# A change to a kernel

A Trainium2 kernel in Tile. Each change is traced through the code before it is run; then its result is given, and at the end why.

## The inputs

From the reference program:

~~~python
kernel_name = 'mk_seq_postln_d1_jaxref_r4_a786d5'
_drawn_inputs = setup_inputs
def setup_inputs(seed: int=0):
    np.random.seed(seed)
    _w = jnp.asarray
    def _L0_attn_setup():
        import jax, jax.numpy as jnp
        import numpy as np
        B, N, E, H = (2, 512, 256, 16)
        D = E // H
        LN_EPS = 1e-05
        key = jax.random.key(seed)
        k1, k2 = jax.random.split(key)
        x = jax.random.normal(k1, (B, N, E), dtype=jnp.float32)
        gamma = jnp.ones((E,), dtype=jnp.float32)
        beta = jnp.zeros((E,), dtype=jnp.float32)
        w_qkv = jax.random.normal(k2, (3 * E, E), dtype=jnp.float32) * E ** (-0.5)
        return {'x': x, 'gamma': gamma, 'beta': beta, 'w_qkv': w_qkv}
    _L0_attn_in = _L0_attn_setup()
    def _L0_ffn_setup():
        import jax, jax.numpy as jnp
        import numpy as np
        D_IN, D_HID = (256, 1024)
        def _ternary(key, shape):
            return jax.random.randint(key, shape, -1, 2).astype(jnp.float32)
        def _tlin(x, w, s):
            return jnp.einsum('bsi,oi->bso', x, w) * s
        key = jax.random.key(seed)
        ks = jax.random.split(key, 12)
        inv = lambda fan: 1.0 / np.sqrt(fan).astype(np.float32)
        return {'x': jax.random.normal(ks[0], (4, 512, D_IN), dtype=jnp.float32), 'w1_w': _ternary(ks[1], (D_HID, D_IN)), 'w1_s': jax.random.uniform(ks[2], (D_HID,), dtype=jnp.float32) * inv(D_IN), 'w2_w': _ternary(ks[3], (D_HID, D_IN)), 'w2_s': jax.random.uniform(ks[4], (D_HID,), dtype=jnp.float32) * inv(D_IN), 'h1_w': _ternary(ks[5], (D_HID, D_HID)), 'h1_s': jax.random.uniform(ks[6], (D_HID,), dtype=jnp.float32) * inv(D_HID), 'h2_w': _ternary(ks[7], (D_HID, D_HID)), 'h2_s': jax.random.uniform(ks[8], (D_HID,), dtype=jnp.float32) * inv(D_HID), 'w3_w': _ternary(ks[9], (D_IN, D_HID)), 'w3_s': jax.random.uniform(ks[10], (D_IN,), dtype=jnp.float32) * inv(D_HID)}
    _L0_ffn_in = _L0_ffn_setup()
    _d = {'L0_attn_x': _L0_attn_in['x'], 'L0_attn_gamma': _L0_attn_in['gamma'], 'L0_attn_beta': _L0_attn_in['beta'], 'L0_attn_w_qkv': _L0_attn_in['w_qkv'], 'L0_ffn_w1_w': _L0_ffn_in['w1_w'], 'L0_ffn_w1_s': _L0_ffn_in['w1_s'], 'L0_ffn_w2_w': _L0_ffn_in['w2_w'], 'L0_ffn_w2_s': _L0_ffn_in['w2_s'], 'L0_ffn_h1_w': _L0_ffn_in['h1_w'], 'L0_ffn_h1_s': _L0_ffn_in['h1_s'], 'L0_ffn_h2_w': _L0_ffn_in['h2_w'], 'L0_ffn_h2_s': _L0_ffn_in['h2_s'], 'L0_ffn_w3_w': _L0_ffn_in['w3_w'], 'L0_ffn_w3_s': _L0_ffn_in['w3_s']}
    _x0 = _d['L0_attn_x']
    _d['L0_attn_x'] = jax.random.normal(jax.random.fold_in(jax.random.key(seed), 1), (1, 4096, 256), dtype=_x0.dtype)
    del _x0
    return _d
def setup_inputs(seed=0):
    import zlib
    import numpy as np
    out = dict(_drawn_inputs(seed))
    spreads = {'L0_attn_gamma': (1.0, 0.2), 'L0_attn_beta': (0.0, 0.1)}
    factors = {'L0_ffn_w1_w': 8.0,
     'L0_ffn_w1_s': 8.0,
     'L0_ffn_w2_w': 8.0,
     'L0_ffn_w2_s': 8.0,
     'L0_ffn_h1_w': 8.0,
     'L0_ffn_h1_s': 8.0,
     'L0_ffn_h2_w': 8.0,
     'L0_ffn_h2_s': 8.0,
     'L0_ffn_w3_w': 8.0,
     'L0_ffn_w3_s': 8.0}
    for name, (base, spread) in spreads.items():
        noise = np.random.default_rng([zlib.crc32(name.encode()), seed]).standard_normal(out[name].shape)
        drawn = base * np.exp(spread * noise) if base else spread * noise
        out[name] = jnp.asarray(drawn.astype(out[name].dtype))
    for name, factor in factors.items():
        out[name] = (out[name] * factor).astype(out[name].dtype)
    return out
~~~

## The kernel

This version passes the check below. Parts that the changes do not touch are left out, as marked.

~~~python
from contextlib import ExitStack, contextmanager
import concourse.bass as bass
import concourse.tile as tile
from concourse import mybir
from concourse.masks import make_identity
F32 = mybir.dt.float32
FR = mybir.dt.float32r
AF = mybir.ActivationFunctionType
ALU = mybir.AluOpType
AX = mybir.AxisListType
PSUM = bass.MemoryType.PSUM
DRAM = bass.MemoryType.DRAM
N, E, H, D = 4096, 256, 16, 16
HID = 1024
HALF = 512
# ... lines 16 to 21 stand in the diff
QB = 4
EXTRA = 5.0
HOLD = 5
# ... lines 25 to 32 stand in the diff
TRANSPOSE = 0.14
BLOCK = 84.0
NEG = -3e38
WEIGHTS = (("w1T", 2, HID), ("w2T", 2, HID), ("h1T", 8, HID), ("h2T", 8, HID), ("w3T", 8, E))
def tokens(ap):
    return ap.rearrange("(t p) e -> p t e", p=P)
class Layer:
    def __init__(self, tc, a):
        self.tc, self.nc, self.a = tc, tc.nc, a
# ... lines 42 to 51 stand in the diff
        block = self.nc.cur_bb.bb
        start = len(block.instructions)
        yield
        last = {}
        for i in block.instructions[start:]:
            if i.engine in engines:
                if i.engine in last:
                    self.after(i, last[i.engine])
                last[i.engine] = i.name
    def chain(self, key):
        inst = self.nc.cur_bb.bb.instructions[-1]
# ... lines 63 to 68 stand in the diff
            dram = self.pool(ctx, "dram", space=DRAM)
            cst = self.pool(ctx, "cst")
            self.small = self.pool(ctx, "small", 4)
            self.qaug = [dram.tile([H, 48, B], F32, name=f"qaug{b}") for b in range(NB)]
            self.kaug = [dram.tile([H, KR, B], F32, name=f"kaug{b}") for b in range(NB)]
            self.vaug = [dram.tile([NQ, P, 4, 4, D + 1], F32, name=f"vaug{b}") for b in range(NB)]
            self.attn = [dram.tile([B, E], F32, name=f"attn{b}") for b in range(NB)]
            self.ident = cst.tile([P, P], F32, name="ident")
            make_identity(nc, self.ident)
            self.mhalf = cst.tile([P, 4], F32, name="mhalf")
            nc.gpsimd.memset(self.mhalf, -0.5)
            self.wbad = cst.tile([P, 22], F32, name="wbad")
            self.wseq = (
                [("glu", g, 0) for g in range(4)]
                + [(n, g, k) for n in ("h1T", "h2T") for g in range(4) for k in range(2)]
                + [("w3T", 0, k) for k in range(2)]
            )
            self.sc = {}
            for n in ("w1_s", "w2_s", "h1_s", "h2_s"):
                self.sc[n] = cst.tile([P, 8], F32, name=n)
            self.w1_half = cst.tile([P, 8], F32, name="w1_half")
            self.s3 = cst.tile([P, E], F32, name="s3")
            with ExitStack() as fctx, self.in_order(mybir.EngineType.PE):
                self.layer(fctx)
            bad = self.verdict(cst)
            with tc.If(bad > 0), ExitStack() as gctx:
                self.general(gctx)
    def scales(self):
        for n, t in self.sc.items():
            self.nc.sync.dma_start(t, self.a[n].rearrange("(c p) -> p c", p=P))
        self.nc.gpsimd.tensor_scalar(self.w1_half, self.sc["w1_s"], 0.5, None, ALU.mult)
        s3 = self.a["w3_s"].rearrange("(o f) -> o f", o=1)
        self.nc.sync.dma_start(self.s3, s3.broadcast_to([P, E]))
    def layernorm(self, dst, src):
        nc, small = self.nc, self.small
        mv = small.tile([P, 4, 2], F32, name="mv")
        for t in range(4):
            st = small.tile([P, 6], F32, name="st")
            nc.vector.bn_stats(st, src[:, t])
            nc.vector.bn_aggr(mv[:, t], st)
        ve = small.tile([P, 4], F32, name="ve")
        nc.gpsimd.tensor_scalar(ve, mv[:, :, 1], EPS, None, ALU.add)
        rs = small.tile([P, 4], F32, name="rs")
        nc.gpsimd.tensor_tensor(rs, ve, self.mhalf, ALU.pow)
        mr = small.tile([P, 4], F32, name="mr")
        nc.vector.scalar_tensor_tensor(mr, mv[:, :, 0], -1.0, rs, ALU.mult, ALU.mult)
# ... lines 115 to 121 stand in the diff
            xb = wk.tile([P, 4, E], F32, name="xb")
            nc.sync.dma_start(xb, tokens(a["x"][b * B : (b + 1) * B]))
            self.layernorm(xb, xb)
            return xb
# ... lines 126 to 132 stand in the diff
                    xn[:, c], tp, AF.Identity, bias=bet[:, c : c + 1], scale=gam[:, c : c + 1]
                )
                yield 4 * TRANSPOSE, True
            xh = wk.tile([P, 2, B], FR, name="xh")
            nc.vector.tensor_copy(xh, xn)
            xl = wk.tile([P, 2, B], FR, name="xl")
            nc.vector.tensor_tensor(xl, xn, xh.bitcast(F32), ALU.subtract)
            parts[b] = xh, xl
        w = one.tile([P, 2, 3 * E], F32, name="wqkv")
# ... lines 142 to 146 left out
        parts = {}
        with self.tc.high_priority():
            xb = norm(0)
            yield from front(0, xb)
        xb = norm(1)
        wh = one.tile([P, 2, 3 * E], FR, name="wh")
        nc.vector.tensor_copy(wh, w)
        wl = one.tile([P, 2, 3 * E], FR, name="wl")
# ... lines 155 to 157 left out
        vst = [one.tile([P, NQ, 4, 4, D + 1], F32, name=f"vst{i}") for i in range(2)]
        for v in vst:
            nc.gpsimd.memset(v, 1.0)
        for b in range(NB):
# ... lines 162 to 173 stand in the diff
                nc.vector.tensor_tensor(kl, kp, kh.bitcast(F32), ALU.subtract)
                for g, i in enumerate(order):
                    for T in range(2):
# ... lines 177 to 183 stand in the diff
                        yield from front(b + 1, xb)
# ... lines 185 to 203 stand in the diff
        ctx = actx
        one = self.pool(ctx, "a1")
        small = self.pool(ctx, "as", 3)
        mk = self.pool(ctx, "mk", 2)
        sk = self.pool(ctx, "sk", 2)
# ... lines 209 to 215 stand in the diff
        self.tail = False
        self.ahead = 0.0
        finished = set()
        queue = list(ORDER[:-1])
        slots = [None] * SLOTS
        turn = 0
        project = self.projections(pctx)
        def piece():
            nonlocal project, turn
            if project:
                for x in project:
                    return x
                project = None
                pctx.close()
                self.feed_pools(fctx)
            for _ in range(SLOTS):
                if not slots[turn] and queue and queue[0] in finished:
                    slots[turn] = self.feed(queue.pop(0), turn)
                if slots[turn]:
# ... lines 235 to 261 stand in the diff
        tri = one.tile([P, P], FR, name="tri")
        nc.vector.tensor_copy(tri, tri_f)
        opsum = ps.tile([P, B], F32, name="opsum")
        nc.vector.memset(opsum, 0.0)
        self.scales()
        steps = [(qb, qd) for qb in ORDER for qd in range(NQ)]
        order = {
            "m": [(qb, qd, kb) for qb, qd in steps for kb in range(qb + 1)],
            "s": [(qb, qd, kb) for qb, qd in steps for kb in [qb] + list(range(qb))],
        }
        loaded, tiles = {"m": 0, "s": 0}, {}
        def fetch(kind, key):
            seq = order[kind]
            j = seq.index(key)
            while loaded[kind] < min(j + 2, len(seq)) and seq[loaded[kind]][2] <= self.projected:
                qb, qd, kb = nxt = seq[loaded[kind]]
                kt = (mk if kind == "m" else sk).tile([P, 2, B], FR, name=kind + "k")
# ... lines 279 to 285 stand in the diff
                    vt = sk.tile([P, 4, 4, D + 1], F32, name="vk")
                    nc.sync.dma_start(
                        vt.rearrange("p t h d -> p (t h d)"), self.vaug[kb][qd].rearrange("p t h d -> p (t h d)")
                    )
                tiles[kind, nxt] = kt, vt
                loaded[kind] += 1
# ... lines 292 to 302 stand in the diff
            for kb in range(qb + 1):
                kt, _ = fetch("m", (qb, qd, kb))
# ... lines 305 to 366 stand in the diff
            for j in range(4):
                nc.tensor.matmul(
                    opsum[32 * j : 32 * j + D + 1, lo:], vt[:, t, j], pt[j // 2][:, j % 2, lo:],
                    start=first, stop=last,
                )
            if not last:
                return
# ... lines 374 to 380 stand in the diff
                rl = small.tile([P, 4, 4], F32, name="rl")
                nc.vector.reciprocal(rl, trv[:, :, :, D])
                ao = wk.tile([P, 4, 4, D], F32, name="ao")
                nc.vector.tensor_tensor(ao, trv[:, :, :, 0:D], rl.unsqueeze(3).to_broadcast([P, 4, 4, D]), ALU.mult)
                nc.sync.dma_start(
                    tokens(self.attn[qb][:, qd * 64 : (qd + 1) * 64]), ao.rearrange("p t j d -> p t (j d)")
# ... lines 387 to 412 stand in the diff
                extra = min(EXTRA, 0.8 * size[i])
                lead = size[i] + extra
                yield False
# ... lines 416 to 483 stand in the diff
        for _ in self.feed(ORDER[-1], 0):
            pass
    def feed_pools(self, ctx):
        self.fw = [self.pool(ctx, f"fw{i}", 3, side="right") for i in range(SLOTS)]
        self.fa = self.pool(ctx, "fa", 4, side="right")
        self.fk = self.pool(ctx, "fk", side="right")
        self.ft = self.pool(ctx, "ft", 2, side="right")
        self.wtiles = [[], []]
    def weights(self, slot, n):
        while len(self.wtiles[slot]) < min(n, len(self.wseq)):
            wt = self.fw[slot].tile([P, 4, 256], FR, name="wt")
            for dst, src in self.sources(len(self.wtiles[slot]), wt):
                self.nc.gpsimd.dma_start(dst, src)
            self.wtiles[slot].append(wt)
        return self.wtiles[slot]
    def start(self, b, slot):
        nc, fk = self.nc, self.fk
        x1 = fk.tile([P, 4, E], F32, name=f"x1{slot}")
        nc.sync.dma_start(x1, tokens(self.a["x"][b * B : (b + 1) * B]))
        at = fk.tile([P, 4, E], F32, name="at")
        nc.sync.dma_start(at, tokens(self.attn[b]))
        nc.gpsimd.tensor_tensor(at, x1, at, ALU.add)
        self.layernorm(x1, at)
        return x1
    def sources(self, j, wt):
        n, g, k = self.wseq[j]
        cols = slice(256 * g, 256 * (g + 1))
        view = lambda name: self.a[name].rearrange("(k p) c -> p k c", p=P)
        if n == "glu":
            return [(wt[:, 2 * i : 2 * i + 2], view(("w1T", "w2T")[i])[:, :, cols]) for i in range(2)]
        return [(wt, view(n)[:, 4 * k : 4 * k + 4, cols])]
    def inspect(self, j, wt):
        nc = self.nc
        raw = self.traw.tile([P, 4, 256], F32, name="raw")
        for dst, src in self.sources(j, raw):
            nc.sync.dma_start(dst, src)
        nc.vector.scalar_tensor_tensor(
            raw, raw, 1.0, wt.bitcast(F32), ALU.mult, ALU.not_equal, accum_out=self.wbad[:, j : j + 1]
        )
# ... lines 523 to 532 stand in the diff
        def pause(n):
            until = self.clock + n
            while self.clock < until and not self.tail:
                yield None, True
        def split(src, hi, lo):
            eng = nc.vector if self.tail else nc.gpsimd
            eng.tensor_copy(hi, src)
            eng.tensor_tensor(lo, src, hi.bitcast(F32), ALU.subtract)
        def pair(pool=None):
# ... lines 542 to 611 stand in the diff
                    self.chain("table")
                self.hold = HOLD
                self.ahead += HOLD / 2
                h = [pair(), pair()]
# ... lines 616 to 639 stand in the diff
        nc.gpsimd.tensor_tensor(ys, ys, x1, ALU.add)
        self.layernorm(ys, ys)
        nc.sync.dma_start(tokens(a["out"][b * B : (b + 1) * B]), ys)
    def general(self, ctx):
        nc, a, sc = self.nc, self.a, self.sc
        fk = self.fk = self.pool(ctx, "fkg")
        fw = self.pool(ctx, "fwg")
        hp = self.pool(ctx, "hpg", 16)
        tmp = self.pool(ctx, "tmpg", 3)
        ps = self.pool(ctx, "fpsg", 8, space=PSUM)
        w = []
        for name, kc, cols in WEIGHTS:
            w.append(fw.tile([P, kc, cols], F32, name=name))
            nc.sync.dma_start(w[-1], a[name].rearrange("(k p) c -> p k c", p=P))
        w1, w2, h1, h2, w3 = w
        bank = lambda: ps.tile([P, B], F32, name="bank")
        def product(wt, c, parts):
            out = bank()
            for k, v in enumerate(parts):
                nc.tensor.matmul(out, wt[:, k, c * P : (c + 1) * P], v, start=k == 0, stop=k == len(parts) - 1)
            return out
        for b in range(NB):
            x1 = self.start(b, 0)
            xt = fk.tile([P, 2, B], F32, name="xt")
            for c in range(2):
                tp = bank()
                for t in range(4):
                    nc.tensor.transpose(tp[:, t * P : (t + 1) * P], x1[:, t, c * P : (c + 1) * P], self.ident)
# ... lines 668 to 670 left out
            for c in range(8):
# ... lines 672 to 674 left out
                h.append(hp.tile([P, B], F32, name="h"))
                nc.vector.scalar_tensor_tensor(h[-1], s2, sc["w2_s"][:, c : c + 1], g, ALU.mult, ALU.mult)
            for wt, sn in ((h1, "h1_s"), (h2, "h2_s")):
                parts, h = h, []
                for c in range(8):
                    s = product(wt, c, parts)
                    h.append(hp.tile([P, B], F32, name="h"))
                    nc.scalar.activation(h[-1], s, AF.Gelu, scale=sc[sn][:, c : c + 1])
            ys = fk.tile([P, 4, E], F32, name="ys")
            for u in range(2):
                yp = bank().rearrange("p (t e) -> p t e", e=E)
# ... lines 686 to 695 left out
    def verdict(self, cst):
        nc = self.nc
        with ExitStack() as ctx:
            ps = self.pool(ctx, "vps", space=PSUM)
            bad = cst.tile([P, 1], F32, name="bad")
            nc.vector.tensor_reduce(bad, self.wbad, AX.X, ALU.add)
            one = cst.tile([P, 1], F32, name="one")
# ... lines 703 to 710 left out
def kernel(**inputs):
# ... lines 712 to 727 left out
    aps = {
        k[:-3]: nc.dram_tensor(k, v.shape, mybir.dt.from_np(v.dtype), kind="ExternalInput").ap()
        for k, v in arrays.items()
    }
    aps["out"] = nc.dram_tensor("out", (N, E), F32, kind="ExternalOutput").ap()
# ... lines 733 to 736 left out
~~~

## The check

Each version is built for the chip and then run in the instruction-level simulator with its race detector on. The run must end, and the outputs must be finite and agree with the reference within bounds. A version can fail by a data race, a semaphore race, a deadlock, NaN or inf, wrong values, a read of memory that it has not written, or a refusal by the build. The simulator fills memory that was never written with NaN and refuses most reads of bytes that still belong to an earlier tile. Tile gives a tile its slot at its first write; tiles of one tag take their slots in the order in which the code first writes them, while other ready work may be reordered; a deadlock over slots is found when the kernel is built. The race detector takes semaphore waits and drains, with what follows from them, as order. Queue order serves between TensorE's matmuls and transposes, except in the row-tile case below; on another engine it does not order a compute instruction's write after an earlier compute instruction's read, whatever the distance. It also counts as data races, when nothing orders them, two engines on one PSUM bank and 32-partition quadrant, reads included; two matmuls from different row tiles of one tiling mode into one bank and quadrant; and two Pool instructions in which different Q7 cores both read or both write the same 16 partitions, the cores being counted from each operand's start partition. A wait on an engine's compute instruction covers its earlier compute instructions. Most reads of SBUF or PSUM bytes last written under another tensor's name are refused, padding included.

## Change 1, to the kernel above

~~~diff
--- before.py
+++ after.py
@@ -16,6 +16,7 @@
 EPS = 1e-5
 P = 128
 B = 512
+KH = P // 2
 NB = N // B
 NQ = H // 4
 KR = 50
@@ -25,8 +26,9 @@
 BACK = 0.06
 PB = 7
 SLOTS = 2
-ROW = 3
-EARLY = 2.0
+LAG = 3
+MOST = 3
+SLACK = 2.0
 ORDER = (0, 1, 3, 4, 5, 6, 7, 2)
 FIRST = 2
 MM = 0.233
@@ -42,10 +44,9 @@
         self.last = {}
     def pool(self, ctx, name, bufs=1, **kw):
         return ctx.enter_context(self.tc.tile_pool(name=name, bufs=bufs, reuse_waits="tile", **kw))
-    def after(self, inst, name):
+    def after(self, inst, name, kind=mybir.DependencyClass.NoSync):
         self.tc.add_manual_dep(
-            inst, name, mybir.DependencyInfo(mybir.DependencyClass.NoSync, mybir.DependencyReason.DATA),
-            reason="in order",
+            inst, name, mybir.DependencyInfo(kind, mybir.DependencyReason.DATA), reason="in order"
         )
     @contextmanager
     def in_order(self, *engines):
@@ -63,6 +64,42 @@
         if key in self.last:
             self.after(inst, self.last[key])
         self.last[key] = inst.name
+    def duo(self):
+        return self.ps.tile([P, 2, B], F32, name="f", tag="f", bufs=4 if self.plain else 1)
+    def single(self):
+        if self.plain:
+            return self.duo()[:, 0]
+        return self.ps.tile([P, B], F32, name="s", tag="s", bufs=5)
+    def free(self):
+        while self.clock < self.taken and not self.plain:
+            yield None, True
+    def products2(self, outs, ops, cost, whole=False):
+        n = len(ops[0])
+        if self.plain or whole:
+            i = 0
+            for out, op in zip(outs, ops):
+                for j, (w, x) in enumerate(op):
+                    self.nc.tensor.matmul(out, w, x, start=j == 0, stop=j == n - 1)
+                    i += 1
+                    if i % 8 == 0 or i == 2 * n:
+                        yield cost * ((i - 1) % 8 + 1), True
+            return
+        for turn in range(2):
+            self.midway = turn == 1
+            while turn and (self.guard is None or self.apart < 3):
+                yield None, True
+            for j in range(n):
+                for e in range(2):
+                    rows = slice(P // 2 * e, P // 2 * (e + 1))
+                    w, x = ops[e ^ turn][j]
+                    self.nc.tensor.matmul(
+                        outs[e ^ turn], w[rows], x[rows], start=turn == j == 0, stop=turn == 1 and j == n - 1
+                    )
+                    if turn and not j and not e:
+                        self.after(self.nc.cur_bb.bb.instructions[-1], self.guard, mybir.DependencyClass.Sync)
+                self.guard = None
+                self.midway = turn == 0 or j < n - 1
+                yield cost, j == n - 1
     def run(self):
         tc, nc, a = self.tc, self.nc, self.a
         with ExitStack() as ctx:
@@ -115,7 +152,7 @@
         for t in range(4):
             nc.scalar.activation(dst[:, t], src[:, t], AF.Identity, bias=mr[:, t : t + 1], scale=rs[:, t : t + 1])
     def projections(self, ctx):
-        nc, a, ps = self.nc, self.a, self.ps
+        nc, a = self.nc, self.a
         one = self.pool(ctx, "p1", side="right")
         wk = self.pool(ctx, "pw", 2, side="right")
         def norm(b):
@@ -126,7 +163,7 @@
         def front(b, xb):
             xn = wk.tile([P, 2, B], F32, name="xn", bufs=1)
             for c in range(2):
-                tp = ps.tile([P, B], F32, name="m", tag="m")
+                tp = self.single()
                 for t in range(4):
                     nc.tensor.transpose(tp[:, t * P : (t + 1) * P], xb[:, t, c * P : (c + 1) * P], self.ident)
                 nc.scalar.activation(
@@ -162,12 +199,14 @@
             xh, xl = parts.pop(b)
             prods = [(wh, xh, c) for c in range(2)] + [(wl, xh, c) for c in range(2)] + [(wh, xl, c) for c in range(2)]
             for off, dst, order in ((E, self.kaug, (0, 0, 1)), (0, self.qaug, (0, 1, 0))):
-                kp = ps.tile([P, 2, B], F32, name="s", tag="s", bufs=3)
-                for T in range(2):
-                    for n, (wp, xp, c) in enumerate(prods):
-                        nc.tensor.matmul(
-                            kp[:, T], wp[:, c, off + T * P : off + (T + 1) * P], xp[:, c], start=n == 0, stop=n == 5
-                        )
+                yield from self.free()
+                kp = self.duo()
+                yield from self.products2(
+                    [kp[:, T] for T in range(2)],
+                    [[(wp[:, c, off + T * P : off + (T + 1) * P], xp[:, c]) for wp, xp, c in prods] for T in range(2)],
+                    MM,
+                )
+                self.taken = self.clock + 4
                 kh = wk.tile([P, 2, B], FR, name="kh")
                 nc.scalar.copy(kh, kp)
                 kl = wk.tile([P, 2, B], FR, name="kl")
@@ -177,7 +216,6 @@
                         (nc.scalar if b == 0 and i == 0 else nc.sync).dma_start(
                             dst[b][8 * T : 8 * T + 8, 16 * g : 16 * g + 16, :], (kh, kl)[i][:, T].bitcast(F32)
                         )
-                yield 12 * MM, True
                 if dst is self.kaug:
                     nc.sync.dma_start(self.kaug[b][:, 48:KR, :], ones)
                     if b + 1 < NB:
@@ -185,19 +223,23 @@
                         if b + 2 < NB:
                             xb = norm(b + 2)
             v = vst[b % 2]
-            vps = ps.tile([P, 4, E], F32, name="s", tag="s", bufs=3)
-            for t in range(4):
-                for n, (wp, xp, c) in enumerate(prods):
-                    nc.tensor.matmul(
-                        vps[:, t], xp[:, c, t * P : (t + 1) * P], wp[:, c, 2 * E :], start=n == 0, stop=n == 5
-                    )
+            yield from self.free()
+            vps = self.duo().rearrange("p u (t e) -> p (u t) e", e=E)
+            for t in range(2):
+                yield from self.products2(
+                    [vps[:, u] for u in (t, t + 2)],
+                    [[(xp[:, c, u * P : (u + 1) * P], wp[:, c, 2 * E :]) for wp, xp, c in prods] for u in (t, t + 2)],
+                    MM / 2,
+                )
+            self.taken = self.clock + 3
             for t in range(4):
                 nc.scalar.copy(v[:, :, t, :, 0:D], vps[:, t].rearrange("p (q h d) -> p q h d", q=NQ, d=D))
             nc.sync.dma_start(
                 self.vaug[b].rearrange("q p t h d -> p q (t h d)"), v.rearrange("p q t h d -> p q (t h d)")
             )
             self.projected = b
-            yield 12 * MM, True
+            if self.plain:
+                yield 0.0, True
     def layer(self, ctx):
         nc = self.nc
         actx, pctx, fctx = ExitStack(), ExitStack(), ctx
@@ -209,7 +251,13 @@
         qp = self.pool(ctx, "qp", QB)
         pp = self.pool(ctx, "pp", PB)
         wk = self.pool(ctx, "aw", 2)
-        ps = self.ps = self.pool(ctx, "aps", space=PSUM)
+        sctx = ExitStack()
+        self.ps = self.pool(sctx, "sps", space=PSUM)
+        self.plain = True
+        self.guard = None
+        self.apart = 0
+        self.midway = False
+        self.taken = 0
         self.projected = -1
         self.clock = 0
         self.hold = 0
@@ -235,27 +283,29 @@
                     x = next(slots[turn], None)
                     if x is None:
                         slots[turn] = None
-                    elif x[0] is not None:
+                    elif x[0] is not None or self.midway:
                         return x
                 turn = (turn + 1) % SLOTS
             return None, True
         while self.projected < FIRST - 1:
             piece()
-        half = P // 2
+        sctx.close()
+        ps = self.ps = self.pool(ctx, "aps", space=PSUM)
+        self.plain = False
         pick_f = wk.tile([P, 2, P], F32, name="ao")
         nc.gpsimd.memset(pick_f, 0.0)
         tri_f = wk.tile([P, P], F32, name="ao")
         nc.gpsimd.memset(tri_f, NEG)
         for e in range(2):
-            rows = slice(half * e, half * (e + 1))
+            rows = slice(KH * e, KH * (e + 1))
             for i in range(2):
                 nc.vector.tensor_copy(
-                    pick_f[rows, i, half * i : half * (i + 1)], self.ident[rows, half * e : half * (e + 1)]
+                    pick_f[rows, i, KH * i : KH * (i + 1)], self.ident[rows, KH * e : KH * (e + 1)]
                 )
-            nc.gpsimd.memset(tri_f[rows, 0:half], 0.0)
+            nc.gpsimd.memset(tri_f[rows, 0:KH], 0.0)
             nc.gpsimd.affine_select(
-                out=tri_f[rows, 0:half], in_=tri_f[rows, 0:half], compare_op=ALU.is_ge, fill=NEG, base=0,
-                pattern=[[-1, half]], channel_multiplier=1,
+                out=tri_f[rows, 0:KH], in_=tri_f[rows, 0:KH], compare_op=ALU.is_ge, fill=NEG, base=0,
+                pattern=[[-1, KH]], channel_multiplier=1,
             )
         pick = one.tile([P, 2, P], FR, name="pick")
         nc.vector.tensor_copy(pick, pick_f)
@@ -279,7 +329,7 @@
                 for e in range(2):
                     hs = slice(4 * qd + e, 4 * qd + 4, 2)
                     nc.sync.dma_start(
-                        kt[half * e : half * e + KR].bitcast(F32), self.kaug[kb][hs].rearrange("r p t -> p r t")
+                        kt[KH * e : KH * e + KR].bitcast(F32), self.kaug[kb][hs].rearrange("r p t -> p r t")
                     )
                 vt = None
                 if kind == "s":
@@ -292,11 +342,12 @@
             return tiles[kind, key]
         qtile = {}
         def row_max(qb, qd):
+            nonlocal wa
             qt = qtile[qb, qd] = qp.tile([P, 2, B], FR, name="qt")
             for e in range(2):
                 hs = slice(4 * qd + e, 4 * qd + 4, 2)
                 nc.sync.dma_start(
-                    qt[half * e : half * e + 48].bitcast(F32), self.qaug[qb][hs].rearrange("r p t -> p r t")
+                    qt[KH * e : KH * e + 48].bitcast(F32), self.qaug[qb][hs].rearrange("r p t -> p r t")
                 )
             mp = small.tile([P, 2, 2, 4, NB], F32, name="mp")
             nc.gpsimd.memset(mp, NEG)
@@ -305,62 +356,66 @@
                 for t in range(4):
                     k1 = (t + 1) * P if kb == qb else B
                     for r in range(2):
-                        m = ps.tile([P, 2, B], F32, name="s", tag="s", bufs=3)
-                        for e in range(2):
-                            rows = slice(half * e, half * e + 48)
-                            nc.tensor.matmul(
-                                m[:, e, :k1], qt[rows, r, t * P : (t + 1) * P], kt[rows, r, :k1],
-                                start=True, stop=kb != qb,
-                            )
-                        for i in range(2 if kb == qb else 0):
-                            for e in range(2):
-                                rows = slice(half * e, half * (e + 1))
-                                nc.tensor.matmul(
-                                    m[:, e, k1 - P + half * i : k1], pick[rows, i], tri[rows, : P - half * i],
-                                    start=False, stop=i == 1,
-                                )
-                        nc.vector.tensor_reduce(mp[:, r, :, t, kb], m[:, :, :k1], AX.X, ALU.max)
-                        yield k1 / (2 * B)
+                        def half(e, kb=kb, kt=kt, t=t, k1=k1, r=r):
+                            m = self.single()
+                            rows = slice(KH * e, KH * e + 48)
+                            whole = slice(KH * e, KH * (e + 1))
+                            todo = [(m[:, :k1], qt[rows, r, t * P : (t + 1) * P], kt[rows, r, :k1])]
+                            if kb == qb:
+                                todo += [(m[:, k1 - P + KH * i : k1], pick[whole, i], tri[whole, : P - KH * i]) for i in range(2)]
+                            def finish():
+                                x = nc.vector.tensor_reduce(mp[:, r, e, t, kb : kb + 1], m[:, :k1], AX.X, ALU.max)
+                                return x.ins.name
+                            return todo, finish
+                        yield half
+                        wa += k1 / (2 * B)
             mx = small.tile([P, 2, 2, 4], F32, name="mx")
             nc.vector.tensor_reduce(mx.rearrange("p e r t -> p r e t"), mp, AX.X, ALU.max)
             def rows():
-                tr = ps.tile([P, 2, B], F32, name="s", tag="s", bufs=3)[:, 0]
+                tr = self.single()
                 nc.tensor.transpose(tr[:16, :P], mx.rearrange("p e r t -> p (e r t)"), self.ident)
-                nm = small.tile([16, P], F32, name="nm")
+                nm = small.tile([16, P], F32, name="nm", bufs=2)
                 nc.scalar.mul(nm, tr[:16, :P], -1.0)
-                hl = small.tile([16, 2, P], FR, name="hl")
+                hl = small.tile([16, 2, P], FR, name="hl", bufs=2)
                 nc.scalar.mul(hl[:, 0], tr[:16, :P], -1.0)
                 nc.vector.tensor_tensor(hl[:, 1], nm, hl[:, 0].bitcast(F32), ALU.subtract)
                 for e in range(2):
                     for g in range(2):
-                        r0 = half * e + 48 + g
+                        r0 = KH * e + 48 + g
                         nc.sync.dma_start(
                             qt[r0 : r0 + 1].bitcast(F32).rearrange("o r (t q) -> o (r t) q", q=P),
                             hl[8 * e : 8 * e + 8, g].bitcast(F32),
                         )
-            late.append([2, rows])
-        def scores(qb, qd, kb, t):
+            late.append([self.clock + 5, rows])
+        def scores(qb, qd, kb, t, *ends_of):
             qt = qtile[qb, qd]
             kt, _ = fetch("s", (qb, qd, kb))
             lo = t * P if kb == qb else 0
-            pt = []
+            pt, done = [], []
             for r in range(2):
-                s = ps.tile([P, 2, B], F32, name="s", tag="s", bufs=3)
-                for e in range(2):
-                    rows = slice(half * e, half * e + KR)
-                    nc.tensor.matmul(
-                        s[:, e, lo:], kt[rows, r, t * P : (t + 1) * P], qt[rows, r, lo:], start=True, stop=True
-                    )
                 p = pp.tile([P, 2, B], F32, name="p")
-                nc.scalar.activation(p[:, :, lo:], s[:, :, lo:], AF.Exp, scale=0.25)
-                self.chain("table")
-                if kb == qb:
-                    nc.gpsimd.affine_select(
-                        out=p[:, :, lo : lo + P], in_=p[:, :, lo : lo + P], compare_op=ALU.is_ge,
-                        fill=0.0, base=0, pattern=[[0, 2], [1, P]], channel_multiplier=-1,
-                    )
                 pt.append(p)
-                yield pt
+                def half(e, r=r, p=p):
+                    s = self.single()
+                    rows = slice(KH * e, KH * e + KR)
+                    def finish():
+                        nonlocal left
+                        x = nc.scalar.activation(p[:, e, lo:], s[:, lo:], AF.Exp, scale=0.25).ins.name
+                        self.chain("table")
+                        done.append(e)
+                        if len(done) % 2:
+                            return x
+                        if kb == qb:
+                            nc.gpsimd.affine_select(
+                                out=p[:, :, lo : lo + P], in_=p[:, :, lo : lo + P], compare_op=ALU.is_ge,
+                                fill=0.0, base=0, pattern=[[0, 2], [1, P]], channel_multiplier=-1,
+                            )
+                        if len(done) == 4:
+                            left -= 1
+                            pending.append((self.clock, qb, qd, kb, t, *ends_of, pt))
+                        return x
+                    return [(s[:, lo:], kt[rows, r, t * P : (t + 1) * P], qt[rows, r, lo:])], finish
+                yield half
         def product(qb, qd, kb, t, first, last, pt):
             lo = t * P if kb == qb else 0
             _, vt = tiles["s", (qb, qd, kb)]
@@ -374,7 +429,7 @@
             osb = wk.tile([P, B], F32, name="osb", bufs=1)
             nc.scalar.copy(osb, opsum)
             def divide():
-                tr = ps.tile([P, 2, B], F32, name="s", tag="s", bufs=3)[:, 0]
+                tr = self.single()
                 for t in range(4):
                     nc.tensor.transpose(tr[:, t * P : (t + 1) * P], osb[:, t * P : (t + 1) * P], self.ident)
                 trv = tr.rearrange("p (t j c) -> p t j c", j=4, c=32)
@@ -387,26 +442,27 @@
                 )
                 if qd == NQ - 1:
                     finished.add(qb)
-            late.append([2, divide])
+            late.append([self.clock + 6, divide])
         late = []
         begun, now, wa, wb = 0, 0, 0.0, 0.0
         size = [4 * qb + 2.5 for qb, _ in steps]
         left = sum(4 * (qb + 1) for qb, _ in steps)
+        ends = 4 * (steps[-1][0] + 1) * NQ
         whole = left - sum(4 * (qb + 1) for qb, _ in steps[: NQ * FIRST])
         self.done = 0.0
         lead = 0.0
         pending = []
         def ahead():
-            nonlocal begun, wa
+            nonlocal begun
             for s in steps:
                 while self.projected < s[0]:
-                    piece()
-                for w in row_max(*s):
-                    wa += w
-                    yield
+                    if piece()[0] is None:
+                        self.clock += 1
+                        apart()
+                yield from row_max(*s)
                 begun += 1
         def behind():
-            nonlocal now, wb, lead, left
+            nonlocal now, wb, lead
             for i, (qb, qd) in enumerate(steps):
                 now = i
                 grow = size[i + 1] - size[i] if i + 1 < len(steps) else 0
@@ -416,68 +472,107 @@
                 units = [(kb, t) for kb in [qb] + list(range(qb)) for t in range(4)]
                 for n, u in enumerate(units):
                     lead = size[i] + grow * n / len(units) + extra
-                    for pt in scores(qb, qd, *u):
+                    for half in scores(qb, qd, *u, n == 0, n + 1 == len(units)):
+                        yield half
                         wb += (4 - u[1]) / 8 if u[0] == qb else 0.5
                         self.ahead = max(0.0, self.ahead - BACK)
-                        if len(pt) == 2:
-                            left -= 1
-                            pending.append((self.clock, qb, qd, *u, n == 0, n + 1 == len(units), pt))
-                        yield True
         def products(n):
             for _ in range(n):
                 _, *x = pending.pop(0)
                 product(*x)
                 if x[5]:
                     break
-        def other():
+        def apart():
+            def half(e):
+                m = self.single()
+                def finish():
+                    x = small.tile([P, 1], F32, name="apart")
+                    return nc.vector.tensor_reduce(x, m[:, :P], AX.X, ALU.max).ins.name
+                return [(m[:, :P], pick[KH * e : KH * e + KH, 0], tri[KH * e : KH * e + KH])], finish
+            slot(half, half)
+        def slot(*halves):
+            x = None
+            jobs = [h(e) for e, h in enumerate(halves)]
+            for n in range(max(len(todo) for todo, _ in jobs)):
+                for todo, _ in jobs:
+                    if n < len(todo):
+                        nc.tensor.matmul(*todo[n], start=n == 0, stop=n == len(todo) - 1)
+            for _, finish in jobs:
+                x = finish() or x
             self.clock += 1
-            ready = sum(x[0] + 1 < self.clock for x in pending)
-            if ready >= 2:
+            if self.guard is None:
+                self.guard = x
+                self.apart = 0
+            else:
+                self.apart += 1
+        def between(n=MOST):
+            if sum(x[0] + LAG <= self.clock for x in pending) >= 2:
                 products(2)
-            else:
-                owed = (NB - 1) * BLOCK * (1 - left / whole) - self.done
-                if (not project and owed < -EARLY or piece()[0] is None) and ready:
-                    products(1)
-            for x in late:
-                x[0] -= 1
+                self.apart += 3
+                return hang(0)
+            if not project:
+                part = 1 - max(0, left - ends) / (whole - ends)
+                owed = max(0.0, part) * (NB - 1 - (left > ends)) * BLOCK + SLACK - self.done
+                n = min(n, int(owed / MM))
+            while n > 0:
+                x, stop = piece()
+                if x is None or stop:
+                    break
+                n -= 1
+            return hang(8)
+        def hang(over):
             n = 0
-            while late and late[0][0] <= 0:
-                late.pop(0)[1]()
-                n += 1
+            for x in list(late):
+                if self.clock >= x[0] + (over if x[1].__name__ == "divide" else 0):
+                    late.remove(x)
+                    x[1]()
+                    n += 1
             return n
         maxima, exps = ahead(), behind()
         next(exps)
-        row, starting, more = 0, True, True
+        starting, more = True, True
         while more:
             can_m = begun < min(now + QB - 1, len(steps))
             can_s = self.hold == 0 or not can_m
             if starting:
                 can_s = can_s and begun > now and not any(f.__name__ == "rows" for _, f in late)
-            if can_m and (wa < wb + lead + self.ahead or not can_s):
-                next(maxima, None)
+            short = wb + lead + self.ahead - wa
+            mj = sj = None
+            if can_m and (short > -2 or not can_s):
+                mj = next(maxima, None)
                 self.hold = max(0, self.hold - 1)
-            elif can_s:
+            if can_s and (short < 2 or mj is None):
                 if 2 * len(pending) + 2 > PB:
                     products(1)
-                got = next(exps, None)
-                more = got is not None
-                starting = got is False
-                if got is not True:
-                    continue
+                    self.apart += 3
+                sj = next(exps, None)
+                more = sj is not None
+                starting = sj is False
+            if mj and sj:
+                slot(mj, sj)
+                between()
+                slot(sj, mj)
+            elif mj or sj:
+                slot(mj or sj, mj or sj)
+            elif starting and more:
+                self.clock += 1
             else:
-                row = ROW
-            row += 1
-            if row >= (ROW if can_m else ROW - 1):
-                row = other()
+                continue
+            between()
         while pending:
             products(1)
+            self.apart += 3
+            while not piece()[1]:
+                pass
+        self.clock += 99
         while late:
             late.pop(0)[1]()
         while queue or any(slots):
             self.clock += 1
-            piece()
+            if piece()[0] is None and self.midway:
+                apart()
         actx.close()
-        self.tail = True
+        self.tail = self.plain = True
         self.tacts = self.pool(fctx, "ta", 4)
         self.traw = self.pool(fctx, "tr", 2)
         self.tps = self.pool(fctx, "tps", 8, space=PSUM)
@@ -523,10 +618,15 @@
     def feed(self, b, slot):
         nc, a, sc, fk, ft = self.nc, self.a, self.sc, self.fk, self.ft
         self.wtiles[slot] = []
-        def bank():
+        def two():
             if self.tail:
-                return self.tps.tile([P, B], F32, name="bank")
-            return self.ps.tile([P, B], F32, name="m", tag="m")
+                return [self.tps.tile([P, B], F32, name="bank") for _ in range(2)]
+            f = self.duo()
+            return [f[:, i] for i in range(2)]
+        def run(*x):
+            for c, stop in self.products2(*x):
+                self.done += c or 0.0
+                yield c, stop
         def spent(c, stop=False):
             self.done += c
             return c, stop
@@ -542,70 +642,76 @@
             return [(pool or self.fa).tile([P, 4, B], FR, name=f"act{slot}") for _ in range(2)]
         x1 = self.start(b, slot)
         self.weights(slot, 2)
-        yield from pause(4)
+        yield from pause(16)
         xh = fk.tile([P, 2, B], FR, name="xh")
         xl = fk.tile([P, 2, B], FR, name="xl")
         for c in range(2):
-            tp = bank()
+            tp = self.tps.tile([P, B], F32, name="bank") if self.tail else self.single()
             for t in range(4):
                 nc.tensor.transpose(tp[:, t * P : (t + 1) * P], x1[:, t, c * P : (c + 1) * P], self.ident)
             nc.scalar.copy(xh[:, c], tp)
             nc.vector.tensor_tensor(xl[:, c], tp, xh[:, c].bitcast(F32), ALU.subtract)
             yield spent(4 * TRANSPOSE, True)
-        yield from pause(1)
+        yield from pause(4)
         h = []
         for c in range(8):
             if c % 4 == 0:
                 h.append(pair())
             wt = self.weights(slot, c // 2 + 2)[c // 2]
             cols = slice(P * (c % 2), P * (c % 2) + P)
-            for i in range(2):
-                s = bank()
-                for k in range(2):
-                    for n, x in enumerate((xh, xl)):
-                        nc.tensor.matmul(s, wt[:, 2 * i + k, cols], x[:, k], start=k == n == 0, stop=k == n == 1)
-                if i == 0:
-                    u = ft.tile([P, B], F32, name="u", bufs=1)
-                    nc.scalar.activation(u, s, AF.Identity, scale=self.w1_half[:, c : c + 1])
-                    th = ft.tile([P, B], F32, name="th")
-                    nc.scalar.activation(th, u, AF.Tanh)
-                    nc.vector.scalar_tensor_tensor(th, th, 1.0, u, ALU.add, ALU.mult)
-                else:
-                    nc.vector.scalar_tensor_tensor(th, s, sc["w2_s"][:, c : c + 1], th, ALU.mult, ALU.mult)
-                    split(th, *(x[:, c % 4] for x in h[-1]))
-                yield spent(4 * MM, True)
+            yield from self.free()
+            s, v = two()
+            yield from run(
+                (s, v), [[(wt[:, 2 * i + k, cols], x[:, k]) for k in range(2) for x in (xh, xl)] for i in range(2)], MM, True
+            )
+            self.taken = self.clock + 3
+            u = ft.tile([P, B], F32, name="u", bufs=1)
+            nc.scalar.activation(u, s, AF.Identity, scale=self.w1_half[:, c : c + 1])
+            w = ft.tile([P, B], F32, name="v", bufs=1)
+            nc.vector.tensor_scalar(w, v, sc["w2_s"][:, c : c + 1], None, ALU.mult)
+            th = ft.tile([P, B], F32, name="th")
+            nc.scalar.activation(th, u, AF.Tanh)
+            nc.vector.scalar_tensor_tensor(th, th, 1.0, u, ALU.add, ALU.mult)
+            (nc.vector if self.tail else nc.gpsimd).tensor_tensor(th, th, w, ALU.mult)
+            split(th, *(x[:, c % 4] for x in h[-1]))
             if self.tail and c % 2:
                 self.inspect(c // 2, wt)
-        yield from pause(2)
+        yield from pause(6)
         for j, sn in ((4, "h1_s"), (12, "h2_s")):
             parts, h = h, []
             if not self.tail:
                 raw = [self.fa.tile([P, 2, B], F32, name=f"raw{i}", bufs=1) for i in range(4)]
-            for c in range(8):
-                g = j + 2 * (c // 2)
+            for d in range(4):
+                g = j + 2 * d
                 wts = self.weights(slot, g + 3)[g : g + 2]
-                cols = slice(P * (c % 2), P * (c % 2) + P)
-                s = bank()
-                for k in range(8):
-                    hi, lo = parts[k // 4]
-                    for n, x in enumerate((hi, lo)):
-                        nc.tensor.matmul(
-                            s, wts[k // 4][:, k % 4, cols], x[:, k % 4], start=k == n == 0, stop=k == 7 and n == 1
-                        )
-                    if k == 3:
-                        yield spent(8 * MM)
+                yield from self.free()
+                outs = two()
+                ops = [
+                    [
+                        (wts[k // 4][:, k % 4, P * i : P * (i + 1)], x[:, k % 4])
+                        for k in range(8)
+                        for x in parts[k // 4]
+                    ]
+                    for i in range(2)
+                ]
+                yield from run(outs, ops, MM)
+                self.taken = self.clock + 3
                 if self.tail:
-                    if c % 2:
-                        for k in range(2):
-                            self.inspect(g + k, wts[k])
-                    if c % 4 == 0:
+                    for k in range(2):
+                        self.inspect(g + k, wts[k])
+                    if d % 2 == 0:
                         h.append(pair(self.tacts if j == 4 else None))
-                    th = ft.tile([P, B], F32, name="th")
-                    nc.scalar.activation(th, s, AF.Gelu, scale=sc[sn][:, c : c + 1])
-                    split(th, *(x[:, c % 4] for x in h[-1]))
-                else:
-                    nc.scalar.activation(raw[c // 2][:, c % 2], s, AF.Identity, scale=sc[sn][:, c : c + 1])
-                yield spent(8 * MM, True)
+                for i, s in enumerate(outs):
+                    c = 2 * d + i
+                    scale = sc[sn][:, c : c + 1]
+                    if self.tail:
+                        th = ft.tile([P, B], F32, name="th")
+                        nc.scalar.activation(th, s, AF.Gelu, scale=scale)
+                        split(th, *(x[:, c % 4] for x in h[-1]))
+                    elif i == 0:
+                        nc.scalar.activation(raw[d][:, i], s, AF.Identity, scale=scale)
+                    else:
+                        nc.vector.tensor_scalar(raw[d][:, i], s, scale, None, ALU.mult)
             if not self.tail:
                 for r in raw:
                     nc.scalar.activation(r, r, AF.Gelu)
@@ -616,24 +722,29 @@
                 for c in range(8):
                     split(raw[c // 2][:, c % 2], *(x[:, c % 4] for x in h[c // 4]))
                 self.weights(slot, g + 5)
-            yield from pause(9)
+            yield from pause(32)
         ys = fk.tile([P, 4, E], F32, name="at")
         wts = self.weights(slot, 22)[20:]
-        for u in range(2):
-            yp = bank().rearrange("p (t e) -> p t e", e=E)
-            for t in range(2):
-                q = (2 * u + t) * P
-                for k in range(8):
-                    hi, lo = h[k // 4]
-                    for n, x in enumerate((hi, lo)):
-                        nc.tensor.matmul(
-                            yp[:, t], x[:, k % 4, q : q + P], wts[k // 4][:, k % 4],
-                            start=k == n == 0, stop=k == 7 and n == 1,
-                        )
+        yield from self.free()
+        yps = [y.rearrange("p (t e) -> p t e", e=E) for y in two()]
+        for t in range(2):
+            yield from run(
+                [yp[:, t] for yp in yps],
+                [
+                    [
+                        (x[:, k % 4, (2 * u + t) * P : (2 * u + t + 1) * P], wts[k // 4][:, k % 4])
+                        for k in range(8)
+                        for x in h[k // 4]
+                    ]
+                    for u in range(2)
+                ],
+                MM / 2,
+            )
+        self.taken = self.clock + 4
+        for u, yp in enumerate(yps):
             nc.vector.tensor_tensor(
                 ys[:, 2 * u : 2 * u + 2], yp, self.s3.unsqueeze(1).to_broadcast([P, 2, E]), ALU.mult
             )
-            yield spent(4 * MM, True)
         if self.tail:
             for k in range(2):
                 self.inspect(20 + k, wts[k])
~~~

### Trace

1. Hunks in order.
- Constants: `KH = 64` added; `ROW`/`EARLY` replaced by `LAG`, `MOST`, `SLACK`.
- `after` gains a dependency class.
- New helpers: `duo` (tag "f", [P,2,512] fp32, two banks), `single` (tag "s", one bank, 5 buffers), `free`, and `products2`, which splits K into two 64-row halves.
- `projections`: k, q and v products go through `products2`; the transposes through `single`.
- `layer`: a first PSUM pool "sps" (plain mode) closes before "aps" opens; `guard`, `apart`, `midway` and `taken` are new state.
- `row_max` and `scores` yield closures, each for one row half and one bank.
- `slot`, `apart`, `between` and `hang` replace `other`.
- `feed`: two-bank outputs `two()`, `run`, new tile "v", more `nc.vector` evacuations.

2. PSUM space. Plain mode: `duo` with `bufs=4` takes 4 x 2 = 8 banks, and `single` in plain mode is `self.duo()[:, 0]`, so there is no second tag. After `sctx.close()`: "f" takes 1 x 2 banks, "s" takes 5, `opsum` takes 1, so 8 of 8. The tail's "tps" of 8 opens after `actx.close()`. "aps" lives on `ctx`, and `ctx = actx`, so it is closed by then. Space closes.

3. Could the `slot` pairs collide across row tiles? In `jobs = [h(e) for e, h in enumerate(halves)]` each half takes its own `self.single()`. With e=0 the rows are 0:48, 0:50 or 0:64; with e=1 they start at 64. The diagonal additions `pick[whole, i], tri[whole, ...]` use the same e, hence the same row tile as the bank's first matmul. Within one tile the bank therefore sees one row tile only. When a bank comes round again, the slot release waits on the `tensor_reduce` or `activation` that read it, and that reader waited for the matmuls. `m[:, :k1]` with k1=512 is exactly one bank. No fault there.

4. Closure correctness. For scores, `done` reaches 4 after two r values times two halves. At an even count the affine_select covers both halves of p, and at 4 the entry is appended to `pending`. With `slot(mj, sj)` then `slot(sj, mj)` each half runs once with e=1 and once with e=0. `p` is [P,2,B], written at `p[:, e, lo:]`, so both halves are filled before the product. `mp[:, r, e, t, kb : kb + 1]` is [P,1] for an [P,k1] input reduced on X; the indices cover the old `mp[:, r, :, t, kb]`. `nonlocal left` and `nonlocal wa` refer to names of `layer`, and both are assigned before the first call.

5. `products2`, first call, non-plain, n=6 for k. Turn 0, each j: e=0 uses rows 0:64 into outs[0]; e=1 uses rows 64:128 into outs[1]. Turn 1: e=0 uses rows 0:64 of ops[1] into outs[1]; e=1 uses rows 64:128 of ops[0] into outs[0]. Each output sums both halves of K, and `start=turn == j == 0` is true only for turn 0, j 0. The arithmetic is right.

6. Is bank outs[1], written by the upper row tile in turn 0, ordered before the lower row tile writes it in turn 1? The code sets `self.guard = None` after each j, and a later `slot` puts the name of its last reduce or exp there. Turn 1 waits while `self.guard is None or self.apart < 3`, then its first matmul gets `self.after(..., self.guard, mybir.DependencyClass.Sync)`. The guard instruction read matmuls issued on TensorE after turn 0's last one, and a wait covers earlier ones; the Trainium skill's tensor engine page says matmuls complete in program order. The guard sits on the first turn-1 matmul, and later ones queue behind it. This crossing is closed.

7. Could another generator slip in between turns and consume the guard? `midway` is true from turn 0 until turn 1's last j, and `piece` returns at once when `x[0] is not None or self.midway`, without advancing `turn`. One `products2` holds the floor. Closed.

8. Now two `products2` calls in succession on one duo. In the v projection `vps = self.duo().rearrange("p u (t e) -> p (u t) e", e=E)` makes vps[:,0] and vps[:,1] the halves of bank F0, and vps[:,2] and vps[:,3] those of F1. The loop `for t in range(2)` calls with `(t, t + 2)`.
- t=0, turn 1, j=5, e=1: rows 64:128 into outs[0] = vps[:,0], bank F0.
- t=1, turn 0, j=0, e=0: rows 0:64 into outs[0] = vps[:,1], bank F0, columns 256:512.
- t=1, turn 0, j=0, e=1: rows 64:128 into F1, while t=0's turn 1 wrote F1 from rows 0:64.
Different columns, but the same bank and all four quadrants, from different row tiles of the 64-row mode.

9. Does anything wait between these? The wait loop is `while turn and (...)`, skipped for turn 0, and the Sync edge needs `if turn and not j and not e`. No `free()` and no new `duo()` stands between t=0 and t=1, so no release wait applies. Operands `xp` and `wp` were already consumed by t=0. Tile gives two TensorE instructions of one tensor queue order only, and the PSUM page of the Trainium skill says different row tiles may not access one bank at the same time and leaves that synchronisation to software.

10. Could an intervening slot supply the order by accident? After the last j, `yield cost, j == n - 1` returns stop, `between` breaks, and typically one `slot` runs before the next `between`. That slot takes two "s" tiles. Their waits are on readers of earlier tiles, likely of matmuls issued before t=0's last one. If `products(2)` comes in between, its wait is on exps at least `LAG` = 3 clocks old; a second slot makes four tiles. So on the ordinary trip (one slot) no wait reaches past t=0's final matmul. In `ahead`, `while self.projected < s[0]: if piece()[0] is None: ...` even issues the pieces back to back with no slot at all.

11. When it is met: `FIRST = 2`, so blocks 0 and 1 run while `self.plain` is true (whole-K, one row tile). Block 2 and later are non-plain, so the v projection of b=2 reaches step 8, and it recurs up to b=7.

12. Other place with the same shape: in `feed`, `yps` come from one `two()`, and `for t in range(2): yield from run([yp[:, t] for yp in yps], ...)` again puts the lower row tile into y0 right after the upper one, with no guard. For k, q and the h layers each call has a fresh `duo`, whose release waits on the readers. The glu call passes `whole=True`, so K stays 128.

13. Remaining: the new `w` tile "v" is written by `tensor_scalar` from PSUM on VectorE and read by GpSimd from SBUF only; `gpsimd.tensor_tensor(th, th, w)` touches no PSUM. `apart` reads `pick` and `tri`, built before any call. Nothing further stands out.

14. Weighing: the turn 0 to turn 1 crossing is carefully guarded, yet the crossing from one call's turn 1 to the next call's turn 0 inside a shared duo is not, in the v projection and in the last feed layer. The values may well be right by queue order, but the detector counts two row tiles in one bank and quadrant. Forecast: a data race, first at the v projection of block 2.

Verdict before the run: it fails with a data race (chance of passing: 12 in 100).

### Result

The version failed with a data race.

~~~text
PsumBankConflict: PSUM bank conflict (core 0): PE WRITE(f_914) and the earlier PE WRITE(f_914) both use PSUM bank 6, partitions 0-31, and nothing orders them: the earlier instruction is PE instruction #374 and engine PE is only synchronized with PE instructions through #354. PSUM collision: two Tensor Engine matmuls from different row tiles (stationary operands at SBUF partitions 64 and 0, tiling mode 64x128) write the same PSUM bank quadrant (partitions 0-127 and 0-127) without ordering. The PE array runs different row tiles of one tiling mode concurrently; on trn2 this is NRT error 1004 (PSUM_COLLISION) at 4 or more fp32 columns per matmul and silently wrong sums at 1-2 columns.
Prior Instruction I-1017 :  PE Matmult out=[dt.float32@f_914_set:[[1024, 128], [1, 256]]] in=[dt.float32r@wh_212_set+99584:[[1536, 64], [1, 256]], dt.float32r@xl_380_set+66048:[[1024, 64], [1, 128]]] start_tensor_calc=False stop_tensor_calc=True tile_size=(64, 128) tile_position=(64, 0)  update:S[PE_49]+=6
Current Instruction I-1027 :  PE Matmult out=[dt.float32@f_914_set+256:[[1024, 128], [1, 256]]] in=[dt.float32r@wh_212_set+512:[[1536, 64], [1, 256]], dt.float32r@xh_378_set+128:[[1024, 64], [1, 128]]] start_tensor_calc=True stop_tensor_calc=False tile_size=(64, 128) tile_position=(0, 0) 
~~~

## Trying a fix

Step 8 found it: I-1017 is `vps[:, 0]`'s last upper-half matmul (`xl`, partition 64), I-1027 `vps[:, 1]`'s first lower-half one, both in bank 6 of f_914, with PE synchronized only through #354. Step 12's `yps` loop repeats it. Each bank must keep its row tile between calls.

~~~diff
--- before.py
+++ after.py
@@ -226,8 +226,8 @@
             yield from self.free()
             vps = self.duo().rearrange("p u (t e) -> p (u t) e", e=E)
-            for t in range(2):
+            for us in ((0, 2), (3, 1)):
                 yield from self.products2(
-                    [vps[:, u] for u in (t, t + 2)],
-                    [[(xp[:, c, u * P : (u + 1) * P], wp[:, c, 2 * E :]) for wp, xp, c in prods] for u in (t, t + 2)],
+                    [vps[:, u] for u in us],
+                    [[(xp[:, c, u * P : (u + 1) * P], wp[:, c, 2 * E :]) for wp, xp, c in prods] for u in us],
                     MM / 2,
                 )
@@ -728,7 +728,7 @@
         yield from self.free()
         yps = [y.rearrange("p (t e) -> p t e", e=E) for y in two()]
-        for t in range(2):
+        for t, us in enumerate(((0, 1), (1, 0))):
             yield from run(
-                [yp[:, t] for yp in yps],
+                [yps[u][:, t] for u in us],
                 [
                     [
@@ -737,5 +737,5 @@
                         for x in h[k // 4]
                     ]
-                    for u in range(2)
+                    for u in us
                 ],
                 MM / 2,
~~~

Reversing the second call's outputs and operands together makes its turn 0 write each bank from the row tile that the first call's turn 1 used, so queue order serves; its turn 1 remains guarded. Each earlier accumulation group is finished before the next `start` clears the bank's bits. No tile or bank is added. The k and q calls of block 2 passed the detector, which supports the guard; a later fault in the feed layers remains the main risk. Chance of passing: 77 in 100.

The patched version passed the check.

The run confirms that the detector accepts the reversed second call. It was not run on a chip. The patch cures the fault: at the call boundary each bank stays with one row tile, where queue order serves, and the guard still orders the crossing inside the second call. It adds no wait and gives up no part of the change. Keeping the row tile between calls is one way, not the only one: a wait that covers the earlier matmuls, like the guard inside a call, would serve too. The `yps` edit was not tested alone.

## Why change 1 failed

The deciding rule, in the message and on the Trainium skill's PSUM page, is that different row tiles of one tiling mode may not write one bank and quadrant unordered; queue order between TensorE instructions does not serve there. The kernel before the change used whole 128-row products at these lines, so it had a single row tile.

The hazard is real on a chip: where the two matmuls overlap, at 256 columns each, both sources give error 1004. The run does not show whether they would overlap.

The trace in hindsight. Steps 8 and 9 decided it and hold: the bank arithmetic for `vps`, then the two `turn` conditions that leave turn 0 unguarded. The result settles step 10's doubt about accidental order at the reported pair: no wait had reached the earlier write. Its "typically one `slot` runs" is read from the main loop; the message neither confirms nor refutes it. Block 2 in step 11 remains likely, since the message names no block. Step 12's second site, `yps` in `feed`, was not run to a report; the patched version mends it too, by reversing the second call. Step 14's "values may well be right by queue order" was not tested, and the PSUM rule speaks against relying on it on the chip.

To carry over. When K is split over row tiles and a guard orders the tiles within one call, check also the crossing from the last matmul of one call to the first of the next wherever both calls write the same PSUM bank and quadrant, whether or not the columns differ.
